# A change to a kernel

A Trainium2 kernel in raw Bass. Each change is traced through the code before it is run; then its result is given, and at the end why.

## The inputs

The reference program's inputs, by name, type and shape:

~~~text
x: float32 [2, 512, 512]
ctx_1024: float32 [2, 1024, 256]
mask_BxS2_bf1: bool [2, 1024]
L0_attn_W_in: float32 [512, 512]
L0_attn_W_out: float32 [512, 512]
L0_attn_log_A: float32 [32, 16]
L0_attn_W_dt: float32 [32, 512]
L0_attn_b_dt: float32 [32]
L0_xattn_Wq: float32 [512, 2048]
L0_xattn_Wk: float32 [256, 1024]
L0_xattn_Wv: float32 [256, 1024]
L0_xattn_Wo: float32 [2048, 512]
L0_ffn_norm1_w: float32 [512]
L0_ffn_norm2_w: float32 [512]
L0_ffn_wq: float32 [512, 2048]
L0_ffn_wk: float32 [512, 512]
L0_ffn_wv: float32 [512, 512]
L0_ffn_wo: float32 [2048, 512]
L0_ffn_gate_w: float32 [512, 8]
L0_ffn_w1: float32 [8, 512, 1024]
L0_ffn_w3: float32 [8, 512, 1024]
L0_ffn_w2: float32 [8, 1024, 512]
~~~

## The kernel

This version passes the check below. Parts that the changes do not touch are left out, as marked.

~~~python
from contextlib import ExitStack
import concourse.bass as bass
import numpy as np
from concourse import mybir
F32 = mybir.dt.float32
F16 = mybir.dt.float16
U8 = mybir.dt.uint8
U32 = mybir.dt.uint32
I32 = mybir.dt.int32
ALU = mybir.AluOpType
ACT = mybir.ActivationFunctionType
AX_X = mybir.AxisListType.X
P = 128
B, S, D = 2, 512, 512
T = B * S
NT = T // P
# ... lines 17 to 23 left out
SCORE_SCALE = float(1.0 / np.sqrt(HD))
E, F = 8, 1024
# ... lines 26 to 31 stand in the diff
        return
    eng.wait_ge(sem, count)
# ... lines 34 to 39 left out
    def sem(name):
        held.append(nc.alloc_semaphore(name=name))
        return held[-1]
# ... lines 43 to 49 left out
        wait, blocks, _, _ = jobs[n]
# ... lines 51 to 53 left out
        for src, off, rows, cols in blocks:
# ... lines 55 to 65 left out
def phase_ssm(nc, X, XT, CT, x, ctxt, mask, W_in, W_out, log_A, W_dt, b_dt, consts, rope_in, weights, fetch, spare, wide, first):
    identF, causal, maskb, flag, ropeC, ropeS, zeros = consts
    WPraw, WP, wp_arrived = weights
    with ExitStack() as st:
        sem = phase_semaphores(nc, st)
        def sb(name, shape, dt):
            return st.enter_context(nc.sbuf_tensor(name, shape, dt))
        def pb(name, shape):
            return st.enter_context(nc.psum_tensor(name, shape, F32))
        H = 32
# ... lines 76 to 107 left out
        bank = [pb(f"bank{i}", [P, 512]) for i in range(8)]
# ... lines 109 to 111 left out
        x_in = [sem(f"x_in{b}") for b in range(B)]
# ... lines 113 to 126 left out
        dt_done, dt_hi, dt_lo, spread, dec_done = (sem("dt_done"), sem("dt_hi"), sem("dt_lo"), sem("spread"),
                                                   sem("dec_done"))
# ... lines 129 to 134 left out
        whole = lambda ap: ap[:, :]
# ... lines 136 to 150 left out
        tr_pe, tr_act, tr_dve, tr_lo = split_banks(nc, sem, jobs, bank[4:8], identF, "first")
# ... lines 152 to 470 left out
def phase_norm(nc, name, X, identF, XT=None, norm_w=None, layer=True, out=None, keep=None,
               rows=None, fetch=(), landed=()):
    with ExitStack() as st:
        sem = phase_semaphores(nc, st)
        def sb(n, shape, dt):
            return st.enter_context(nc.sbuf_tensor(f"{name}_{n}", shape, dt))
# ... lines 477 to 486 left out
        XR = 4 if rows is None else NT
        xw = sb("xw", [P, 4, D], F32) if rows is None else rows
        bank = [st.enter_context(nc.psum_tensor(f"{name}_bank{i}", [P, 512], F32)) for i in range(4)]
# ... lines 490 to 592 left out
    arrived = nc.alloc_semaphore(name=f"{name}_first_in")
# ... lines 594 to 602 left out
def attention(nc, name, X, XT, KVT, identF, weights, Wq, Wk, Wv, Wo, kv_heads, groups, keys, mask_of, flag, rope, ready=False, tail=None,
# ... lines 604 to 609 left out
    causal = rope is not None
# ... lines 611 to 643 left out
    def slot_jobs(h, j, first, last, late=None):
# ... lines 645 to 654 left out
    with ExitStack() as st:
        sem = phase_semaphores(nc, st)
        def sb(n, shape, dt):
            return st.enter_context(nc.sbuf_tensor(f"{name}_{n}", shape, dt))
# ... lines 659 to 750 left out
        def width(t):
            return (t + 1) * P if causal else keys
# ... lines 753 to 1209 left out
        def _(dve):
# ... lines 1211 to 1365 left out
            if tail is not None:
                norm_dve(dve, 6)
# ... lines 1368 to 1374 stand in the diff
        def sb(n, shape, dt):
            return st.enter_context(nc.sbuf_tensor(f"route_{n}", shape, dt))
        idf = sb("idf", [P, NT, 8], F32)
# ... lines 1378 to 1397 stand in the diff
        @block.sync
        def _(sp):
            dst, src, landed = w2_load
            sp.dma_start(dst, src).then_inc(landed, 16)
        @block.gpsimd
# ... lines 1403 to 1410 stand in the diff
            nc.gpsimd.affine_select(out=earlier[:], in_=zero[:], compare_op=ALU.is_ge, fill=1.0, base=0,
# ... lines 1412 to 1417 stand in the diff
        @block.tensor
        def _(pe):
            pe.wait_ge(picks_done, 1)
            pe.wait_ge(mats_done, 2)
            nc.tensor.matmul(psR[:, 0:NT * E], earlier16[:], picks[:].rearrange("p t e -> p (t e)"), start=True, stop=False)
# ... lines 1423 to 1435 left out
        def _(dve):
            steps = [0]
            def chained(ins):
                steps[0] += 1
                ins.then_inc(chain, 1)
                dve.wait_ge(chain, steps[0])
# ... lines 1442 to 1448 stand in the diff
            chained(last)
            nc.vector.tensor_tensor(picks[:], onehot[:, 0], onehot[:, 1], ALU.add).then_inc(picks_done, 1)
            nc.vector.tensor_tensor(firstf[:], onehot[:, 0, :, 0], onehot[:, 1, :, 0], ALU.add).then_inc(chain, 1)
            steps[0] += 1
            dve.wait_ge(ex_done, 1)
            chained(nc.vector.tensor_scalar(ex1[:], ex[:], 1.0, None, ALU.add))
            chained(nc.vector.reciprocal(p12[:, 0, :], ex1[:]))
            chained(nc.vector.tensor_tensor(p12[:, 1, :], ex[:], p12[:, 0, :], ALU.mult))
            dve.wait_ge(rank_ready, 1)
# ... lines 1458 to 1474 stand in the diff
        def sb(n, shape, dt):
            return st.enter_context(nc.sbuf_tensor(f"rmoe_{n}", shape, dt))
        def pb(n):
            return st.enter_context(nc.psum_tensor(f"rmoe_{n}", [P, 512], F32))
        XR = X2[:, 0:CTL, :]
        YR = X2[:, CTL:2 * CTL, :]
# ... lines 1481 to 1488 stand in the diff
        mv = sb("mv", [P, NT, 2], F32)
# ... lines 1490 to 1492 left out
        psG = [pb(f"psG{i}") for i in range(2)]
        psU = [pb(f"psU{i}") for i in range(2)]
        psY = [pb(f"psY{i}") for i in range(2)]
        psT = [pb(f"psT{i}") for i in range(2)]
        first_bank = psT + psY
# ... lines 1498 to 1505 stand in the diff
        YH = halves_of(YR).rearrange("p (r l d) -> p r l d", r=CTL, l=2)
        negm, shift = sb("negm", [P, NT], F32), sb("shift", [P, NT], F32)
        Y1, Y2 = XW, XT[:].rearrange("p l k t -> p (l k t)").bitcast(F32).rearrange("p (t d) -> p t d", d=D)
        scattered, x_in = sem("scattered"), sem("x_in")
        w13_in, w2_in, w13_hi, w13_done, w2_hi, w2_done = (
            sem("w13_in"), sem("w2_in"), sem("w13_hi"), sem("w13_done"), sem("w2_hi"), sem("w2_done"))
        tr_ready, tr_hi, tr_lo = sem("tr_ready"), sem("tr_hi"), sem("tr_lo")
        pad_zeroed, turned, sp_passed = sem("pad_zeroed"), sem("turned"), sem("sp_passed")
        up_ready, silu_done, h_done, h_hi, h_lo = (
            sem("up_ready"), sem("silu_done"), sem("h_done"), sem("h_hi"), sem("h_lo"))
        down_ready, y_copied = sem("down_ready"), sem("y_copied")
        y_stored = [sem(f"y_stored{r}") for r in range(CTL)]
        gathered = [sem(f"gathered{t}") for t in range(NT)]
        chosen_done, y_hi, y_lo, part_ready = sem("chosen_done"), sem("y_hi"), sem("y_lo"), sem("part_ready")
# ... lines 1520 to 1526 stand in the diff
            sem("half_done"), sem("stats_done"), sem("mv_done"), sem("ve_done"), sem("rstd_done"), sem("ln_done"),
# ... lines 1528 to 1579 stand in the diff
                sp.dma_start(out[i // TPB, (i % TPB) * P:(i % TPB + 1) * P, :], X[:, i, :]).then_inc(out_done, 16)
            sp.wait_ge(out_done, 16 * NT)
        @block.gpsimd
        def _(pool):
            pool.wait_ge(slots_done, 1)
            for t in range(NT):
                for k in range(2):
                    pool.indirect_dma_start(out=XG, out_offset=bass.IndirectOffsetOnAxis(ap=slots[:, k, t:t + 1], axis=0),
                                            in_=XPF[:, t, :], in_offset=None).then_inc(scattered, 16)
# ... lines 1589 to 1600 stand in the diff
                    pool.indirect_dma_start(out=dst[:, t, :], out_offset=None, in_=YG,
                                            in_offset=bass.IndirectOffsetOnAxis(ap=slots[:, k, t:t + 1], axis=0)
                                            ).then_inc(gathered[t], 16)
            for i in range(NT):
                pool.wait_ge(mv_done, i + 1)
                nc.gpsimd.tensor_scalar(ve[:, i:i + 1], mv[:, i, 1:2], EPS, 1.0, ALU.add, ALU.mult).then_inc(ve_done, 1)
                nc.gpsimd.tensor_scalar(negm[:, i:i + 1], mv[:, i, 0:1], -1.0, 1.0, ALU.mult, ALU.mult).then_inc(negm_done, 1)
# ... lines 1608 to 1610 left out
                pool.wait_ge(negm_done, i + 1)
# ... lines 1612 to 1647 stand in the diff
                for t in range(1, NT if last_e else 0):
                    own_part(t)
            def own_part(t):
                if t == NT - 1:
                    pe.wait_ge(added, 1)
                if t == 0:
                    pe.wait_ge(h_done, E * FC)
                pe.wait_ge(spread_in[t], 16)
# ... lines 1656 to 1663 stand in the diff
                w = min(CAP, (t + 1) * P)
                pe.wait_ge(picked_done, n + 1)
                for k in range(DC):
                    for hx in range(2):
                        last = nc.tensor.matmul(first_bank[k][:, 0:w], XP[:, t, hx, k * P:(k + 1) * P], picked[:, t, 0:w],
# ... lines 1669 to 1673 left out
        def _(act):
            def rows_high():
                for k in range(DC):
                    act.wait_ge(tr_ready, k + 1)
                    nc.scalar.copy(XGT[:, 0, k, 0:CAP], first_bank[k][:, 0:CAP]).then_inc(tr_hi, 1)
# ... lines 1679 to 1705 stand in the diff
            w13_high(w13_pieces[4:8])
            over_experts(act, step)
# ... lines 1708 to 1712 left out
        def _(dve):
            def rows_low():
                for k in range(DC):
                    dve.wait_ge(tr_hi, k + 1)
                    nc.vector.tensor_tensor(XGT[:, 1, k, 0:CAP], first_bank[k][:, 0:CAP], XGT[:, 0, k, 0:CAP],
                                            ALU.subtract).then_inc(tr_lo, 1)
            def w13_low(e, pieces):
                for i in pieces:
                    dst, src = w13_pieces[i]
                    dve.wait_ge(w13_hi, 8 * e + i + 1)
                    nc.vector.tensor_tensor(dst[:, 1], src, dst[:, 0], ALU.subtract).then_inc(w13_done, 1)
            def combine(t):
                dve.wait_ge(gathered[t], 32)
                nc.vector.scalar_tensor_tensor(out=X[:, t, :], in0=Y1[:, t, :], scalar=p12[:, 0, t:t + 1],
                                               in1=X[:, t, :], op0=ALU.mult, op1=ALU.add).then_inc(combined, 1)
# ... lines 1728 to 1744 stand in the diff
                        for t in range(2 * f, 2 * f + 2):
                            nc.vector.tensor_scalar(chosen[:, t, :], row1[:], last_at[:, t:t + 1], None,
                                                    ALU.is_equal).then_inc(chosen_done, 1)
# ... lines 1748 to 1772 stand in the diff
                dve.wait_ge(stats_done, t + 1)
                nc.vector.bn_aggr(mv[:, t, :], stats[:, t, :]).then_inc(mv_done, 1)
            steps = [0]
            def chained(ins):
                steps[0] += 1
                ins.then_inc(chain, 1)
                dve.wait_ge(chain, steps[0])
            for t in reversed(range(NT)):
# ... lines 1781 to 1802 stand in the diff
        def sb(n, shape, dt):
# ... lines 1804 to 1809 stand in the diff
        psG = [pb(f"psG{i}", [P, 512]) for i in range(2)]
        psU = [pb(f"psU{i}", [P, 512]) for i in range(2)]
        psY = [pb(f"psY{i}", [P, 512]) for i in range(2)]
        s = lambda n: sem(f"moe_{n}")
        pool_passed = s("pool_passed")
        w13_in, w2_in = s("w13_in"), s("w2_in")
# ... lines 1816 to 1821 stand in the diff
            emit(0, True, False)
            with eng.Fori(1, E - 1) as e:
                emit(e, False, False)
            emit(E - 1, False, True)
        @block.sync
        def _(sp):
            def load(e):
                wait_from(sp, w13_done, e * 8)
                for i, w in enumerate((w1, w3)):
                    sp.dma_start(W13raw[:, i, :, :], w[bass.ds(e, 1)].rearrange("o (k p) f -> p (o k) f", p=P)).then_inc(w13_in, 16)
# ... lines 1832 to 1839 left out
        def _(pool):
            def split_w13(e, i):
                at = (i // 2, slice((i % 2) * 512, (i % 2) * 512 + 512))
# ... lines 1843 to 1915 left out
        def _(dve):
            def expert_steps(e, first, last):
                for q in range(UP):
                    n = e * UP + q
                    dve.wait_ge(silu_done, n + 1)
                    wait_from(dve, h_split, n - 3)
                    nc.vector.tensor_tensor(HF[q % 4][:], psU[q % 2][:, :], SG[q % 2][:], ALU.mult).then_inc(h_done, 1)
                for t in range(NT):
                    dve.wait_ge(down_ready, e * NT + t + 1)
# ... lines 1925 to 1930 stand in the diff
                  gate_w, w1, w3, w2, rope_in, XG, YG, out):
    with ExitStack() as st:
        def sb(name, shape, dt):
            return st.enter_context(nc.sbuf_tensor(name, shape, dt))
        X = sb("X", [P, NT, D], F32)
        XT = sb("XT", [P, 2, DC, T], F16)
        identF = sb("identF", [P, P], F32)
        causal = sb("causal", [P, S], F32)
        flag = sb("flag", [P, B], F32)
        ropeC = sb("ropeC", [P, S], F32)
        ropeS = sb("ropeS", [P, S], F32)
# ... lines 1942 to 1950 stand in the diff
        first = sb("first", [P, 2 * DC * F], F32)[:]
        XW, XPF = wide[:, 0], wide[:, 1]
        XP = XPF.rearrange("p t d -> p (t d)").bitcast(F16).rearrange("p (t l d) -> p t l d", l=2, d=D)
        W13raw = first.rearrange("p (i k f) -> p i k f", i=2, k=DC)
# ... lines 1955 to 1960 left out
        lg = sb("lg", [P, NT, E], F32)
        top = sb("top", [P, NT, 8], F32)
        idx = sb("idx", [P, NT, 8], U32)
        arrived = [nc.alloc_semaphore(name=f"first_{w}_in") for w in ("w13", "w2")]
        next_loads = [(W13raw[:, i, k, :], w[0, k * P:(k + 1) * P, :], arrived[0])
                      for i, w in enumerate((w1, w3)) for k in range(DC)]
        with ExitStack() as cross:
            CT = cross.enter_context(nc.sbuf_tensor("CT", [P, 2, DCTX // P, B * S2], F16))
            maskb = cross.enter_context(nc.sbuf_tensor("maskb", [P, B, S2], F32))
# ... lines 1970 to 1972 left out
            attention(nc, "xa", X, XT, CT, identF, weights, xWq, xWk, xWv, xWo, 8, 2, S2,
                      lambda b, t: maskb[:, b, :], flag, None, ready=True, turned=wide,
                      tail=(norm1_w, X2, (own_raw, own_split, own_in), own_loads, own_wo[:, 0, :], kept))
        attention(nc, "sa", X, XT, XT, identF, (own_raw, own_split, own_in), wq, wk, wv, wo, 4, 4, S,
                  lambda b, t: causal[:, S - (t + 1) * P:S], None, (ropeC, ropeS), ready=True, clear=cleared, wo_raw=own_wo,
                  turned=wide[:, :, TPB:, :],
                  route=(norm2_w, XW, XP, gate_w, lg, top, idx, next_loads, zeroed, 16 * len(cleared), kept))
# ... lines 1980 to 2000 stand in the diff
    ang = inv[:, None] * np.arange(S, dtype=np.float32)[None, :]
# ... lines 2002 to 2025 left out
~~~

## The check

Each version is built for the chip and then run in the instruction-level simulator with its race detector on. The run must end, and the outputs must be finite and agree with the reference within bounds. A version can fail by a data race, a semaphore race, a deadlock, NaN or inf, wrong values, a read of memory that it has not written, or a refusal by the build. The simulator fills memory that was never written with NaN and refuses most reads of bytes that still belong to an earlier tile. The race detector takes semaphore waits and drains, with what follows from them, as order. Queue order serves between TensorE's matmuls and transposes, except in the row-tile case below; on another engine it does not order a compute instruction's write after an earlier compute instruction's read, whatever the distance. It also counts as data races, when nothing orders them, two engines on one PSUM bank and 32-partition quadrant, reads included; two matmuls from different row tiles of one tiling mode into one bank and quadrant; and two Pool instructions in which different Q7 cores both read or both write the same 16 partitions, the cores being counted from each operand's start partition. A wait on an engine's compute instruction covers its earlier compute instructions. Most reads of SBUF or PSUM bytes last written under another tensor's name are refused, padding included.

## Change 1, to the kernel above

~~~diff
--- before.py
+++ after.py
@@ -26,6 +26,13 @@
 FC = F // P
 CAP = 352
 CTL = -(-CAP // P)
+CAPS = (352, 352, 336, 304, 288, 272, 256, 240)
+FIRST_ROW = tuple(sum(CAPS[:p]) for p in range(E))
+TILES = tuple(-(-c // P) for c in CAPS)
+TILES_BEFORE = tuple(sum(TILES[:p]) for p in range(E + 1))
+ROWS = sum(CAPS)
+PINNED = 16384.0
+LAST = E - 1
 PAIRS = ((0, 0), (0, 1), (1, 0))
 def wait_from(eng, sem, count):
     if isinstance(count, int) and count <= 0:
@@ -1368,7 +1375,8 @@
                 norm_dve(dve, 7)
 def w13_split_pieces(W13, W13raw):
     return [(W13[:, :, :, k, c:c + F // 2], W13raw[:, :, k, c:c + F // 2]) for c in (0, F // 2) for k in range(DC)]
-def phase_route(nc, W13raw, W13, W2raw, w2_load, arrived, lg, top, idx, wts, p12, onehot, rank, row1, first_at, over):
+def phase_route(nc, W13raw, W13, W2raw, w2_load, arrived, lg, top, idx, p12, onehot, rank, row1, first_at,
+                expert, row_of, counts, over):
     with ExitStack() as st:
         named = phase_semaphores(nc, st)
         sem = lambda n: named(f"route_{n}")
@@ -1378,20 +1386,22 @@
         dlt = sb("dlt", [P, NT], F32)
         ex = sb("ex", [P, NT], F32)
         ex1 = sb("ex1", [P, NT], F32)
-        expert = sb("expert", [P, E], F32)
-        base = sb("base", [P, E], F32)
         picks = sb("picks", [P, NT, E], F16)
-        part = sb("part", [P, 2, NT, E], F32)
         firstf = sb("firstf", [P, NT], F32)
-        counts = sb("counts", [P, 1], F32)
+        pin = sb("pin", [P, E], F32)
+        limit = sb("limit", [P, E], F32)
+        more = sb("more", [P, E, E], F32)
+        above = sb("above", [P, E], F32)
+        excess = sb("excess", [P, E], F32)
+        most = sb("most", [P, 1], F32)
         zero = sb("zero", [P, P], F32)
         earlier = sb("earlier", [P, P], F32)
         earlier16 = sb("earlier16", [P, P], F16)
         ones16 = sb("ones16", [P, P], F16)
         psR = st.enter_context(nc.psum_tensor("route_psR", [P, 512], F32))
         psC = st.enter_context(nc.psum_tensor("route_psC", [P, 512], F32))
-        iota_done, zero_done, tri_done, mats_done, row_done = (
-            sem("iota_done"), sem("zero_done"), sem("tri_done"), sem("mats_done"), sem("row_done"))
+        iota_done, zero_done, tri_done, mats_done, row_done, tables_done = (
+            sem("iota_done"), sem("zero_done"), sem("tri_done"), sem("mats_done"), sem("row_done"), sem("tables_done"))
         dlt_done, ex_done, chain = sem("dlt_done"), sem("ex_done"), sem("chain")
         picks_done, rank_ready, counts_ready = sem("picks_done"), sem("rank_ready"), sem("counts_ready")
         block = st.enter_context(nc.Block())
@@ -1403,8 +1413,6 @@
         def _(pool):
             nc.gpsimd.iota(expert[:], pattern=[[1, E]], base=0, channel_multiplier=0,
                            allow_small_or_imprecise_dtypes=True).then_inc(iota_done, 1)
-            nc.gpsimd.iota(base[:], pattern=[[CAP, E]], base=0, channel_multiplier=0,
-                           allow_small_or_imprecise_dtypes=True).then_inc(iota_done, 1)
             nc.gpsimd.memset(ones16[:], 1.0).then_inc(mats_done, 1)
             nc.gpsimd.memset(zero[:], 0.0).then_inc(zero_done, 1)
             pool.wait_ge(zero_done, 1)
@@ -1412,6 +1420,12 @@
                                     pattern=[[-1, P]], channel_multiplier=1).then_inc(tri_done, 1)
             pool.wait_ge(tri_done, 1)
             nc.gpsimd.tensor_copy(earlier16[:], earlier[:]).then_inc(mats_done, 1)
+            nc.gpsimd.memset(pin[:, 0:1], PINNED).then_inc(tables_done, 1)
+            nc.gpsimd.memset(pin[:, 1:E], 0.0).then_inc(tables_done, 1)
+            for p in range(E):
+                nc.gpsimd.memset(limit[:, p:p + 1], CAPS[p] + (0.0 if p else PINNED)).then_inc(tables_done, 1)
+            for p in range(E):
+                nc.gpsimd.memset(row_of[:, p:p + 1], float(FIRST_ROW[p])).then_inc(tables_done, 1)
             nc.gpsimd.iota(row1[:], pattern=[[1, CTL * P]], base=1, channel_multiplier=0,
                            allow_small_or_imprecise_dtypes=True).then_inc(row_done, 1)
             pool.wait_ge(row_done, 1)
@@ -1442,7 +1456,7 @@
             wide = [P, NT, E]
             nc.vector.tensor_tensor(dlt[:], top[:, :, 1], top[:, :, 0], ALU.subtract).then_inc(dlt_done, 1)
             chained(nc.vector.tensor_copy(idf[:], idx[:]))
-            dve.wait_ge(iota_done, 2)
+            dve.wait_ge(iota_done, 1)
             for k in range(2):
                 last = nc.vector.tensor_tensor(onehot[:, k], expert[:].unsqueeze(1).broadcast_to(wide),
                                                idf[:, :, k:k + 1].broadcast_to(wide), ALU.is_equal)
@@ -1458,17 +1472,19 @@
             chained(nc.vector.scalar_tensor_tensor(
                 out=first_at[:], in0=psR[:, 0:NT * E].rearrange("p (t e) -> p t e", e=E)[:, :, 0], scalar=1.0, in1=firstf[:],
                 op0=ALU.add, op1=ALU.mult))
+            chained(nc.vector.tensor_copy(rank[:], psR[:, 0:NT * E].rearrange("p (t e) -> p t e", e=E)))
+            dve.wait_ge(tables_done, 2 + 2 * E)
             dve.wait_ge(counts_ready, 1)
-            chained(nc.vector.tensor_reduce(counts[:], psC[:, 0:E], AX_X, ALU.max))
-            chained(nc.vector.tensor_scalar(over[:], counts[:], float(CAP), None, ALU.is_gt))
-            chained(nc.vector.tensor_tensor(rank[:], psR[:, 0:NT * E].rearrange("p (t e) -> p t e", e=E),
-                                            base[:].unsqueeze(1).broadcast_to(wide), ALU.add))
-            for k in range(2):
-                last = nc.vector.tensor_tensor(part[:, k], onehot[:, k], p12[:, k, :].unsqueeze(2).broadcast_to(wide), ALU.mult)
-            chained(last)
-            chained(nc.vector.tensor_tensor(wts[:], part[:, 0], part[:, 1], ALU.add))
-def phase_moe_routed(nc, X, X2, XT, XW, XPF, XP, XG, YG, identF, w1, w3, w2, W13raw, W13, W2raw, W2, p12, wts, onehot,
-                     rank, row1, first_at, arrived, spare, out):
+            square = [P, E, E]
+            chained(nc.vector.tensor_tensor(counts[:], psC[:, 0:E], pin[:], ALU.add))
+            chained(nc.vector.tensor_tensor(more[:], counts[:].unsqueeze(1).broadcast_to(square),
+                                            limit[:].unsqueeze(2).broadcast_to(square), ALU.is_gt))
+            chained(nc.vector.tensor_reduce(above[:], more[:], AX_X, ALU.add))
+            chained(nc.vector.tensor_tensor(excess[:], above[:], expert[:], ALU.subtract))
+            chained(nc.vector.tensor_reduce(most[:], excess[:], AX_X, ALU.max))
+            chained(nc.vector.tensor_scalar(over[:], most[:], 0.0, None, ALU.is_gt))
+def phase_moe_routed(nc, X, X2, XT, XW, XPF, XP, XG, YG, identF, w1, w3, w2, W13raw, W13, W2raw, W2, p12, onehot,
+                     rank, row1, first_at, expert, row_of, counts, arrived, spare, out):
     with ExitStack() as st:
         named = phase_semaphores(nc, st)
         sem = lambda n: named(f"rmoe_{n}")
@@ -1481,8 +1497,7 @@
         halves_of = lambda ap: ap.rearrange("p r d -> p (r d)").bitcast(F16)
         XR16 = halves_of(XR).rearrange("p (r c) -> p r c", r=CTL)
         XGT = sb("XGT", [P, 2, DC, CTL * P], F16)
-        SG = [r[:, 0:CAP] for r in spare[0:2]]
-        HF = [r[:, 0:CAP] for r in spare[2:4]]
+        SG, HF = spare[0:2], spare[2:4]
         HT = sb("HT", [P, 2, FC, CAP], F16)
         picked = HT[:, 0]
         stats = sb("stats", [P, NT, 6], F32)
@@ -1498,8 +1513,21 @@
         slots = sb("slots", [P, 2, NT], U32)
         slotf = sb("slotf", [P, 2, NT], F32)
         part = sb("part", [P, 2, NT, E], F32)
-        lastf = sb("lastf", [P, NT], F32)
+        highest = sb("highest", [P, NT], F32)
         last_at = sb("last_at", [P, NT], F32)
+        last_part = sb("last_part", [P, 2, NT], F32)
+        last_wt = sb("last_wt", [P, NT], F32)
+        key = sb("key", [P, E], F32)
+        more = sb("more", [P, E, E], F32)
+        place = sb("place", [P, E], F32)
+        at_place = sb("at_place", [P, E, E], F32)
+        picked_row = sb("picked_row", [P, E, E], F32)
+        base = sb("base", [P, E], F32)
+        named_at = sb("named_at", [P, E, E], F32)
+        order = sb("order", [P, E], F32)
+        order32 = sb("order32", [P, E], I32)
+        folded = X2[:, 2 * CTL, :]
+        tail_pairs = X2[:, 2 * CTL + 1, :].bitcast(F16).rearrange("p (f c) -> p f c", f=FC)
         xp_space = XPF.rearrange("p t d -> p (t d)").bitcast(F16)
         chosen = xp_space[:, 0:NT * CTL * P].rearrange("p (t c) -> p t c", t=NT)
         spread = xp_space[:, NT * CTL * P:2 * NT * CTL * P].rearrange("p (r t) -> p r t", r=CTL)
@@ -1520,7 +1548,7 @@
         spread_in = [sem(f"spread_in{t}") for t in range(NT)]
         negm_done, shift_done = sem("negm_done"), sem("shift_done")
         part_bank = [psG[0], psG[1], psU[0], psU[1], psT[0], psT[1], psY[1], psG[0]]
-        reach = [min(CTL, t + 1) for t in range(NT)]
+        reach = [min(TILES[LAST], t + 1) for t in range(NT)]
         picked_done, chain, slots_done, x_added = sem("picked_done"), sem("chain"), sem("slots_done"), sem("x_added")
         combined, added = sem("combined"), sem("added")
         half_done, stats_done, mv_done, ve_done, rstd_done, ln_done, out_done = (
@@ -1528,52 +1556,64 @@
             sem("out_done"))
         w13_pieces = w13_split_pieces(W13, W13raw)
         w2_pieces = [(W2[:, :, i, :], W2raw[:, i, :]) for i in range(FC)]
-        xg_v, yg_v = (g.rearrange("(e c) d -> e c d", c=CAP) for g in (XG, YG))
-        def width(r):
-            return min(P, CAP - r * P)
+        order_done, folded_done = sem("order_done"), sem("folded_done")
+        FOLD = P // 2
+        def width(p, r):
+            return min(P, CAPS[p] - r * P)
+        def packs(p, r):
+            return r == 2 and width(p, r) <= FOLD
+        def folds_before(p):
+            return sum(folds(q) for q in range(p))
+        def folds(p):
+            return TILES[p] > 2 and packs(p, 2)
+        def x_loads(p):
+            return (CAPS[p] >= P) + (CAPS[p] % P > 0)
         block = st.enter_context(nc.Block())
         def over_experts(eng, emit):
-            emit(0, True, False)
-            with eng.Fori(1, E - 1) as e:
-                emit(e, False, False)
-            emit(E - 1, False, True)
+            for p in range(E):
+                emit(p, p == 0, p == LAST)
         @block.sync
         def _(sp):
-            def load_rows(e):
-                wait_from(sp, turned, 16 * CTL * (e - 1))
-                whole = CAP // P
-                sp.dma_start(XR[:, 0:whole, :], xg_v[bass.ds(e, 1), 0:whole * P].rearrange(
-                    "o (r p) d -> p (o r) d", p=P)).then_inc(x_in, 16)
-                sp.dma_start(XR[0:CAP % P, whole, :], xg_v[bass.ds(e, 1), whole * P:CAP].rearrange(
-                    "o p d -> p (o d)")).then_inc(x_in, 16)
-            def turn_rows(e):
-                sp.wait_ge(x_in, 32 * (e + 1))
-                sp.wait_ge(up_ready, FC * (e + 1))
+            def load_rows(p):
+                wait_from(sp, turned, 16 * (TILES_BEFORE[p] - TILES[0]))
+                whole, at, rest = CAPS[p] // P, FIRST_ROW[p], CAPS[p] % P
+                sp.dma_start(XR[:, 0:whole, :], XG[at:at + whole * P, :].rearrange(
+                    "(r p) d -> p r d", p=P)).then_inc(x_in, 16)
+                if rest:
+                    sp.dma_start(XR[0:rest, whole, :], XG[at + whole * P:at + CAPS[p], :]).then_inc(x_in, 16)
+            def turn_rows(p):
+                sp.wait_ge(x_in, 16 * sum(x_loads(q) for q in range(1, p + 1)))
+                sp.wait_ge(up_ready, FC * p)
                 stand_apart(sp, sp_passed)
-                for r in range(CTL):
+                for r in range(TILES[p]):
                     sp.dma_start_transpose(out=XGT[:, :, :, r * P:(r + 1) * P].rearrange("p l k t -> p (l k) t"),
                                            in_=XR16[:, r, :]).then_inc(turned, 16)
-            def step(e, first, last):
+            def step(p, first, last):
                 if not last:
-                    sp.wait_ge(w13_done, 8 * (e + 1))
+                    sp.wait_ge(w13_done, 8 * (p + 1))
+                    if first:
+                        sp.wait_ge(order_done, 1)
+                        named.extend(sp.value_load(order32[0:1, q:q + 1], min_val=0, max_val=E - 1) for q in range(1, E))
                     for i, w in enumerate((w1, w3)):
-                        sp.dma_start(W13raw[:, i, :, :], w[bass.ds(e + 1, 1)].rearrange("o (k p) f -> p (o k) f", p=P)).then_inc(w13_in, 16)
+                        sp.dma_start(W13raw[:, i, :, :], w[bass.ds(named[p], 1)].rearrange("o (k p) f -> p (o k) f", p=P)).then_inc(w13_in, 16)
                     if first:
                         sp.wait_ge(scattered, 16 * 2 * NT)
                         sp.wait_ge(pad_zeroed, 1)
-                    load_rows(e + 1)
-                    sp.wait_ge(w2_done, FC * (e + 1))
-                    sp.dma_start(W2raw[:], w2[bass.ds(e + 1, 1)].rearrange("o (k p) d -> p (o k) d", p=P)).then_inc(w2_in, 16)
-                    turn_rows(e)
+                    load_rows(p + 1)
+                    sp.wait_ge(w2_done, FC * (p + 1))
+                    sp.dma_start(W2raw[:], w2[bass.ds(named[p], 1)].rearrange("o (k p) d -> p (o k) d", p=P)).then_inc(w2_in, 16)
+                    turn_rows(p + 1)
                 if last:
                     for t in range(NT):
                         sp.wait_ge(chosen_done, t + 1)
                         stand_apart(sp, sp_passed)
                         sp.dma_start_transpose(out=spread[:, :, t * P:(t + 1) * P],
                                                in_=chosen[:, t, :]).then_inc(spread_in[t], 16)
-                for r in range(0 if last else CTL):
-                    sp.wait_ge(y_copied, CTL * e + r + 1)
-                    sp.dma_start(yg_v[bass.ds(e, 1), r * P:r * P + width(r)].rearrange("o p d -> p (o d)"), YR[0:width(r), r, :]).then_inc(y_stored[r], 16)
+                for r in range(0 if last else TILES[p]):
+                    at = FIRST_ROW[p] + r * P
+                    sp.wait_ge(y_copied, TILES_BEFORE[p] + r + 1)
+                    sp.dma_start(YG[at:at + width(p, r), :], YR[0:width(p, r), r, :]).then_inc(y_stored[r], 16)
+            named = []
             over_experts(sp, step)
             for i in range(NT):
                 sp.wait_ge(ln_done, i + 1)
@@ -1589,12 +1629,13 @@
             for i in range(NT):
                 nc.gpsimd.tensor_tensor(X[:, i, :], X[:, i, :], X2[:, i, :], ALU.add).then_inc(x_added, 1)
             pool.wait_ge(x_added, NT)
-            nc.gpsimd.memset(XR16[CAP % P:P, CTL - 1, :], 0.0).then_inc(pad_zeroed, 1)
-            pool.wait_ge(pad_zeroed, 1)
+            nc.gpsimd.memset(XR16[CAPS[1] % P:P, CTL - 1, :], 0.0).then_inc(pad_zeroed, 1)
+            nc.gpsimd.memset(tail_pairs, 0.0).then_inc(pad_zeroed, 1)
+            pool.wait_ge(pad_zeroed, 2)
             nc.gpsimd.memset(half[:], -0.5).then_inc(half_done, 1)
             pool.wait_ge(half_done, 1)
             for r in range(CTL):
-                pool.wait_ge(y_stored[r], 16 * (E - 1))
+                pool.wait_ge(y_stored[r], 16 * sum(TILES[p] > r for p in range(LAST)))
             pool.wait_ge(scattered, 16 * 2 * NT)
             for t in range(NT):
                 for k, dst in enumerate((Y1, Y2)):
@@ -1612,36 +1653,40 @@
                 nc.gpsimd.tensor_tensor(shift[:, i:i + 1], negm[:, i:i + 1], rstd[:, i:i + 1], ALU.mult).then_inc(shift_done, 1)
         @block.tensor
         def _(pe):
-            def step(e, first, last_e):
+            def step(p, first, last_e):
+                c = CAPS[p]
                 if first:
                     pe.wait_ge(tr_lo, DC)
                 else:
-                    pe.wait_ge(turned, 16 * CTL * e)
+                    pe.wait_ge(turned, 16 * (TILES_BEFORE[p + 1] - TILES[0]))
                 for f in range(FC):
-                    n = e * FC + f
+                    n = p * FC + f
                     if f % (FC // 2) == 0:
-                        pe.wait_ge(w13_done, 8 * e + (8 if f else 4))
+                        pe.wait_ge(w13_done, 8 * p + (8 if f else 4))
                     wait_from(pe, h_done, n - 1)
                     for w, bank in ((0, psG), (1, psU)):
                         for i, (hw, hx) in enumerate(PAIRS):
                             for k in range(DC):
-                                last = nc.tensor.matmul(bank[f % 2][:, 0:CAP], W13[:, hw, w, k, f * P:(f + 1) * P],
-                                                        XGT[:, hx, k, 0:CAP], start=(i + k == 0),
+                                last = nc.tensor.matmul(bank[f % 2][:, 0:c], W13[:, hw, w, k, f * P:(f + 1) * P],
+                                                        XGT[:, hx, k, 0:c], start=(i + k == 0),
                                                         stop=(i == 2 and k == DC - 1))
                     last.then_inc(up_ready, 1)
-                for r in range(CTL):
+                for r in range(TILES[p]):
                     y = r % 2
-                    wait_from(pe, y_copied, e * CTL + (min(r, 1) if last_e else r) - 1 if r else e * CTL)
-                    if last_e and r == 2:
-                        pe.wait_ge(y_lo, 1)
-                    w = width(r)
+                    wait_from(pe, y_copied, TILES_BEFORE[p] + max(r - 1, 0))
+                    w = width(p, r)
                     for k in range(FC):
                         if r == 0:
-                            pe.wait_ge(w2_done, e * FC + k + 1)
-                            pe.wait_ge(h_lo, e * FC + k + 1)
-                        for i, (hh, hw) in enumerate(PAIRS):
-                            last = nc.tensor.matmul(psY[y][0:w, :], HT[:, hh, k, r * P:r * P + w], W2[:, hw, k, :],
-                                                    start=(i + k == 0), stop=(i == 2 and k == FC - 1))
+                            pe.wait_ge(w2_done, p * FC + k + 1)
+                            pe.wait_ge(h_lo, p * FC + k + 1)
+                        if packs(p, r):
+                            for hw in range(2):
+                                last = nc.tensor.matmul(psY[y][:, :], tail_pairs[:, k, :], W2[:, hw, k, :],
+                                                        start=(hw + k == 0), stop=(hw == 1 and k == FC - 1))
+                        else:
+                            for i, (hh, hw) in enumerate(PAIRS):
+                                last = nc.tensor.matmul(psY[y][0:w, :], HT[:, hh, k, r * P:r * P + w], W2[:, hw, k, :],
+                                                        start=(i + k == 0), stop=(i == 2 and k == FC - 1))
                     last.then_inc(down_ready, 1)
                     if last_e and r == 1:
                         own_part(0)
@@ -1656,8 +1701,8 @@
                 for r in range(reach[t]):
                     pe.wait_ge(y_lo, r + 1)
                     for l in range(2):
-                        last = nc.tensor.matmul(part_bank[t][:, :], spread[0:width(r), r, t * P:(t + 1) * P],
-                                                YH[0:width(r), r, l, :], start=(r + l == 0),
+                        last = nc.tensor.matmul(part_bank[t][:, :], spread[0:width(LAST, r), r, t * P:(t + 1) * P],
+                                                YH[0:width(LAST, r), r, l, :], start=(r + l == 0),
                                                 stop=(r == reach[t] - 1 and l == 1))
                 last.then_inc(part_ready, 1)
             for n, t in enumerate(reversed(range(NT))):
@@ -1679,27 +1724,34 @@
             def w13_high(pieces):
                 for dst, src in pieces:
                     nc.scalar.copy(dst[:, 0], src).then_inc(w13_hi, 1)
-            def step(e, first, last):
+            def step(p, first, last):
                 if first:
                     act.wait_ge(arrived[1], 16)
                 else:
-                    act.wait_ge(w2_in, 16 * e)
-                wait_from(act, down_ready, CTL * e)
+                    act.wait_ge(w2_in, 16 * p)
+                wait_from(act, down_ready, TILES_BEFORE[p])
+                c = CAPS[p]
                 for f in range(FC):
-                    n = e * FC + f
+                    n = p * FC + f
                     act.wait_ge(up_ready, n + 1)
-                    nc.scalar.activation(SG[f % 2], psG[f % 2][:, 0:CAP], ACT.Silu).then_inc(silu_done, 1)
+                    nc.scalar.activation(SG[f % 2][:, 0:c], psG[f % 2][:, 0:c], ACT.Silu).then_inc(silu_done, 1)
                     dst, src = w2_pieces[f]
                     nc.scalar.copy(dst[:, 0], src).then_inc(w2_hi, 1)
                     act.wait_ge(h_done, n + 1)
-                    nc.scalar.copy(HT[:, 0, f, :], HF[f % 2]).then_inc(h_hi, 1)
+                    if folds(p):
+                        if folds_before(p) + f == 0:
+                            act.wait_ge(pad_zeroed, 2)
+                        nc.scalar.copy(HT[:, 0, f, 0:2 * P], HF[f % 2][:, 0:2 * P])
+                        nc.scalar.copy(tail_pairs[:, f, 0:c - 2 * P], HF[f % 2][:, 2 * P:c]).then_inc(h_hi, 1)
+                    else:
+                        nc.scalar.copy(HT[:, 0, f, 0:c], HF[f % 2][:, 0:c]).then_inc(h_hi, 1)
                 if not last:
-                    act.wait_ge(w13_in, 32 * (e + 1))
+                    act.wait_ge(w13_in, 32 * (p + 1))
                     w13_high(w13_pieces)
-                for r in range(CTL if last else 0):
-                    act.wait_ge(down_ready, CTL * e + r + 1)
-                    act.wait_ge(y_stored[r], 16 * e)
-                    nc.scalar.copy(YH[0:width(r), r, 0, :], psY[r % 2][0:width(r), :]).then_inc(y_hi, 1)
+                for r in range(TILES[p] if last else 0):
+                    act.wait_ge(down_ready, TILES_BEFORE[p] + r + 1)
+                    act.wait_ge(y_stored[r], 16 * sum(TILES[q] > r for q in range(p)))
+                    nc.scalar.copy(YH[0:width(p, r), r, 0, :], psY[r % 2][0:width(p, r), :]).then_inc(y_hi, 1)
             act.wait_ge(arrived[0], 16 * 2 * DC)
             w13_high(w13_pieces[0:4])
             rows_high()
@@ -1728,17 +1780,25 @@
                 dve.wait_ge(combined, 2 * t + 1)
                 nc.vector.scalar_tensor_tensor(out=X[:, t, :], in0=Y2[:, t, :], scalar=p12[:, 1, t:t + 1],
                                                in1=X[:, t, :], op0=ALU.mult, op1=ALU.add).then_inc(combined, 1)
-            def step(e, first, last):
+            def step(p, first, last):
+                c = CAPS[p]
                 for f in range(FC):
-                    n = e * FC + f
+                    n = p * FC + f
                     dve.wait_ge(silu_done, n + 1)
                     wait_from(dve, h_lo, n - 1)
-                    nc.vector.tensor_tensor(HF[f % 2], psU[f % 2][:, 0:CAP], SG[f % 2], ALU.mult).then_inc(h_done, 1)
+                    nc.vector.tensor_tensor(HF[f % 2][:, 0:c], psU[f % 2][:, 0:c], SG[f % 2][:, 0:c], ALU.mult).then_inc(h_done, 1)
                     dst, src = w2_pieces[f]
                     dve.wait_ge(w2_hi, n + 1)
                     nc.vector.tensor_tensor(dst[:, 1], src, dst[:, 0], ALU.subtract).then_inc(w2_done, 1)
                     dve.wait_ge(h_hi, n + 1)
-                    nc.vector.tensor_tensor(HT[:, 1, f, :], HF[f % 2], HT[:, 0, f, :], ALU.subtract).then_inc(h_lo, 1)
+                    if folds(p):
+                        nc.vector.tensor_tensor(HT[:, 1, f, 0:2 * P], HF[f % 2][:, 0:2 * P], HT[:, 0, f, 0:2 * P],
+                                                ALU.subtract)
+                        nc.vector.tensor_tensor(tail_pairs[:, f, FOLD:FOLD + c - 2 * P], HF[f % 2][:, 2 * P:c],
+                                                tail_pairs[:, f, 0:c - 2 * P], ALU.subtract).then_inc(h_lo, 1)
+                    else:
+                        nc.vector.tensor_tensor(HT[:, 1, f, 0:c], HF[f % 2][:, 0:c], HT[:, 0, f, 0:c],
+                                                ALU.subtract).then_inc(h_lo, 1)
                     if last and f < NT // 2:
                         if f == 0:
                             dve.wait_ge(scattered, 16 * 2 * NT)
@@ -1748,25 +1808,33 @@
                     if last and f >= FC // 2:
                         for t in range(2 * f - FC, 2 * f - FC + 2):
                             combine(t)
-                for r in range(CTL):
-                    if not last:
-                        w13_low(e + 1, range(3 * r, min(3 * r + 3, 8)))
+                for r in range(TILES[p]):
                     if last:
                         dve.wait_ge(y_hi, r + 1)
-                        nc.vector.tensor_tensor(YH[0:width(r), r, 1, :], psY[r % 2][0:width(r), :],
-                                                YH[0:width(r), r, 0, :], ALU.subtract).then_inc(y_lo, 1)
+                        nc.vector.tensor_tensor(YH[0:width(p, r), r, 1, :], psY[r % 2][0:width(p, r), :],
+                                                YH[0:width(p, r), r, 0, :], ALU.subtract).then_inc(y_lo, 1)
                         if r:
                             finish_rows(r - 1)
                         continue
-                    dve.wait_ge(down_ready, CTL * e + r + 1)
-                    wait_from(dve, y_stored[r], 16 * e)
+                    w13_low(p + 1, range(3 * r, 8 if r == TILES[p] - 1 else 3 * r + 3))
+                    dve.wait_ge(down_ready, TILES_BEFORE[p] + r + 1)
+                    wait_from(dve, y_stored[r], 16 * sum(TILES[q] > r for q in range(p)))
                     if first and r == 0:
                         dve.wait_ge(x_added, NT)
-                    nc.vector.tensor_copy(YR[0:width(r), r, :], psY[r % 2][0:width(r), :]).then_inc(y_copied, 1)
+                    w = width(p, r)
+                    if packs(p, r):
+                        i = folds_before(p)
+                        dve.wait_ge(y_copied, TILES_BEFORE[p] + r)
+                        nc.vector.tensor_copy(folded[0:w, :], psY[r % 2][FOLD:FOLD + w, :]).then_inc(folded_done, 1)
+                        dve.wait_ge(folded_done, i + 1)
+                        nc.vector.tensor_tensor(YR[0:w, r, :], psY[r % 2][0:w, :], folded[0:w, :],
+                                                ALU.add).then_inc(y_copied, 1)
+                    else:
+                        nc.vector.tensor_copy(YR[0:w, r, :], psY[r % 2][0:w, :]).then_inc(y_copied, 1)
             def finish_rows(t):
                 dve.wait_ge(part_ready, t + 1)
                 dve.wait_ge(combined, 2 * t + 2)
-                nc.vector.scalar_tensor_tensor(out=X[:, t, :], in0=part_bank[t][:, :], scalar=wts[:, t, E - 1:E],
+                nc.vector.scalar_tensor_tensor(out=X[:, t, :], in0=part_bank[t][:, :], scalar=last_wt[:, t:t + 1],
                                                in1=X[:, t, :], op0=ALU.mult, op1=ALU.add).then_inc(added, 1)
                 dve.wait_ge(added, t + 1)
                 nc.vector.bn_stats(stats[:, t, :], X[:, t, :]).then_inc(stats_done, 1)
@@ -1781,22 +1849,39 @@
                 w = min(CAP, (t + 1) * P)
                 nc.vector.tensor_scalar(picked[:, t, 0:w], row1[:, 0:w], first_at[:, t:t + 1], None,
                                         ALU.is_equal).then_inc(picked_done, 1)
+            square, rows = [P, E, E], [P, NT, E]
+            chained(nc.vector.scalar_tensor_tensor(out=key[:], in0=counts[:], scalar=float(2 * E), in1=expert[:],
+                                                   op0=ALU.mult, op1=ALU.subtract))
+            chained(nc.vector.tensor_tensor(more[:], key[:].unsqueeze(1).broadcast_to(square),
+                                            key[:].unsqueeze(2).broadcast_to(square), ALU.is_gt))
+            chained(nc.vector.tensor_reduce(place[:], more[:], AX_X, ALU.add))
+            chained(nc.vector.tensor_tensor(at_place[:], expert[:].unsqueeze(1).broadcast_to(square),
+                                            place[:].unsqueeze(2).broadcast_to(square), ALU.is_equal))
+            chained(nc.vector.tensor_tensor(picked_row[:], at_place[:], row_of[:].unsqueeze(1).broadcast_to(square), ALU.mult))
+            chained(nc.vector.tensor_reduce(base[:], picked_row[:], AX_X, ALU.add))
+            chained(nc.vector.tensor_tensor(rank[:], rank[:], base[:].unsqueeze(1).broadcast_to(rows), ALU.add))
             for k in range(2):
                 last = nc.vector.tensor_tensor(part[:, k], onehot[:, k], rank[:], ALU.mult)
             chained(last)
             chained(nc.vector.tensor_reduce(slotf[:], part[:], AX_X, ALU.add))
             nc.vector.tensor_copy(slots[:], slotf[:]).then_inc(slots_done, 1)
-            first_row = float((E - 1) * CAP)
-            chained(nc.vector.tensor_tensor(lastf[:], onehot[:, 0, :, E - 1], onehot[:, 1, :, E - 1], ALU.add))
-            chained(nc.vector.scalar_tensor_tensor(out=last_at[:], in0=rank[:, :, E - 1], scalar=1.0 - first_row,
-                                                   in1=lastf[:], op0=ALU.add, op1=ALU.mult))
+            chained(nc.vector.tensor_tensor(named_at[:], at_place[:].rearrange("p e q -> p q e"),
+                                            expert[:].unsqueeze(1).broadcast_to(square), ALU.mult))
+            chained(nc.vector.tensor_reduce(order[:], named_at[:], AX_X, ALU.add))
+            nc.vector.tensor_copy(order32[:], order[:]).then_inc(order_done, 1)
             w13_low(0, range(4))
             rows_low()
             w13_low(0, range(4, 8))
+            last_row = float(FIRST_ROW[LAST])
+            chained(nc.vector.tensor_tensor(highest[:], slotf[:, 0, :], slotf[:, 1, :], ALU.max))
+            chained(nc.vector.tensor_scalar(last_at[:], highest[:], 1.0 - last_row, None, ALU.add))
+            chained(nc.vector.scalar_tensor_tensor(out=last_part[:], in0=slotf[:], scalar=last_row, in1=p12[:],
+                                                   op0=ALU.is_ge, op1=ALU.mult))
+            chained(nc.vector.tensor_tensor(last_wt[:], last_part[:, 0, :], last_part[:, 1, :], ALU.add))
             over_experts(dve, step)
-            for t in range(CTL - 1, NT):
+            for t in range(TILES[LAST] - 1, NT):
                 finish_rows(t)
-def phase_moe_dense(nc, X, X2, XT, wts, w1, w3, w2, W13raw, W13, W2raw, W2, scratch,
+def phase_moe_dense(nc, X, X2, XT, p12, onehot, w1, w3, w2, W13raw, W13, W2raw, W2, scratch,
                     arrived):
     with ExitStack() as st:
         sem = phase_semaphores(nc, st)
@@ -1804,6 +1889,7 @@
             return st.enter_context(nc.sbuf_tensor(f"moe_{n}", shape, dt))
         def pb(n, shape):
             return st.enter_context(nc.psum_tensor(f"moe_{n}", shape, F32))
+        wts, part = sb("wts", [P, NT, E], F32), sb("part", [P, 2, NT, E], F32)
         SG = [sb(f"SG{i}", [P, S], F32) for i in range(2)]
         HF = [sb(f"HF{i}", [P, S], F32) for i in range(4)]
         HT = [r.rearrange("p t d -> p (t d)").bitcast(F16).rearrange("p (f t) -> p f t", f=FC) for r in scratch]
@@ -1816,6 +1902,7 @@
         w13_hi, w13_done, w2_hi, w2_done = s("w13_hi"), s("w13_done"), s("w2_hi"), s("w2_done")
         up_ready, silu_done, h_done, h_hi, h_split = s("up_ready"), s("silu_done"), s("h_done"), s("h_hi"), s("h_split")
         down_ready, added, x_added = s("down_ready"), s("added"), s("x_added")
+        part_done, wts_done = s("part_done"), s("wts_done")
         UP = B * FC
         block = st.enter_context(nc.Block())
         def over_experts(eng, emit):
@@ -1925,6 +2012,12 @@
                     wait_from(dve, added, (e - 1) * NT + t + 1)
                     nc.vector.scalar_tensor_tensor(out=X[:, t, :], in0=psY[t % 2][:, :], scalar=wts[:, t, bass.ds(e, 1)],
                                                    in1=X[:, t, :], op0=ALU.mult, op1=ALU.add).then_inc(added, 1)
+            for k in range(2):
+                nc.vector.tensor_tensor(part[:, k], onehot[:, k], p12[:, k, :].unsqueeze(2).broadcast_to([P, NT, E]),
+                                        ALU.mult).then_inc(part_done, 1)
+            dve.wait_ge(part_done, 2)
+            nc.vector.tensor_tensor(wts[:], part[:, 0], part[:, 1], ALU.add).then_inc(wts_done, 1)
+            dve.wait_ge(wts_done, 1)
             dve.wait_ge(x_added, NT)
             over_experts(dve, expert_steps)
 def decoder_layer(nc, x, ctxt, mask, W_in, W_out, log_A, W_dt, b_dt, xWq, xWk, xWv, xWo, norm1_w, norm2_w, wq, wk, wv, wo,
@@ -1942,9 +2035,9 @@
         zeros = sb("zeros", [P, D], F32)
         zeroed, kept = nc.alloc_semaphore(name="zeroed"), nc.alloc_semaphore(name="kept")
         xg = XG.rearrange("(n p r) d -> n p r d", p=P, r=2)
-        cleared = [(xg[i], zeros[:].unsqueeze(1).broadcast_to([P, 2, D]), zeroed) for i in range(E * CAP // (2 * P))]
-        for r in range(CTL):
-            at, w = (E - 1) * CAP + r * P, min(P, CAP - r * P)
+        cleared = [(xg[i], zeros[:].unsqueeze(1).broadcast_to([P, 2, D]), zeroed) for i in range(-(-ROWS // (2 * P)))]
+        for r in range(TILES[LAST]):
+            at, w = FIRST_ROW[LAST] + r * P, min(P, CAPS[LAST] - r * P)
             cleared.append((YG[at:at + w, :], zeros[0:w, :], zeroed))
         X2 = sb("X2", [P, NT, D], F32)[:]
         wide = sb("wide", [P, 2, NT, D], F32)[:]
@@ -1980,21 +2073,21 @@
         W13 = sb("W13", [P, 2, 2, DC, F], F16)
         W2raw = sb("W2raw", [P, FC, D], F32)
         W2 = sb("W2", [P, 2, FC, D], F16)
-        wts = sb("wts", [P, NT, E], F32)
         p12 = sb("p12", [P, 2, NT], F32)
         onehot = sb("onehot", [P, 2, NT, E], F32)
         rank = sb("rank", [P, NT, E], F32)
         row1 = sb("row1", [P, CTL * P], F32)
         first_at = sb("first_at", [P, NT], F32)
+        expert, row_of, counts = (sb(n, [P, E], F32) for n in ("expert", "row_of", "counts"))
         over = sb("over", [P, 1], I32)
         phase_route(nc, W13raw, W13, W2raw, (W2raw[:], w2[0].rearrange("(k p) d -> p k d", p=P), arrived[1]), arrived, lg,
-                    top, idx, wts, p12, onehot, rank, row1, first_at, over)
+                    top, idx, p12, onehot, rank, row1, first_at, expert, row_of, counts, over)
         overfull = nc.values_load(over[0:1, 0:1], min_val=0, max_val=1)
         with nc.If(overfull < 1):
-            phase_moe_routed(nc, X, X2, XT, XW, XPF, XP, XG, YG, identF, w1, w3, w2, W13raw, W13, W2raw, W2, p12, wts,
-                             onehot, rank, row1, first_at, arrived, (ropeC, ropeS, causal, zeros), out)
+            phase_moe_routed(nc, X, X2, XT, XW, XPF, XP, XG, YG, identF, w1, w3, w2, W13raw, W13, W2raw, W2, p12,
+                             onehot, rank, row1, first_at, expert, row_of, counts, arrived, (ropeC, ropeS, causal, zeros), out)
         with nc.Else():
-            phase_moe_dense(nc, X, X2, XT, wts, w1, w3, w2, W13raw, W13, W2raw, W2, (XW, X2), arrived)
+            phase_moe_dense(nc, X, X2, XT, p12, onehot, w1, w3, w2, W13raw, W13, W2raw, W2, (XW, X2), arrived)
             phase_norm(nc, "n4", X, identF, out=out)
 def rope_tables():
     inv = (1.0 / np.float32(1e6) ** (np.arange(0, HD, 2, dtype=np.float32) / np.float32(HD))).astype(np.float32)
~~~

### Trace

1. The hunks, in order.
- Constants: CAPS; FIRST_ROW = 0, 352, 704, 1040, 1344, 1632, 1904, 2160; TILES = 3,3,3,3,3,3,2,2; TILES_BEFORE = 0,3,6,9,12,15,18,20,22; ROWS = 2400.
- phase_route: `base`, `part` and `wts` leave; `pin`, `limit`, `more`, `above`, `excess`, `most` and `tables_done` enter. One iota goes and 18 Pool memsets come. `rank` is copied from psR, and `over` is computed anew.
- phase_moe_routed: SG and HF unsliced; small DVE tiles; `folded` = X2[:, 6], `tail_pairs` = X2[:, 7]; `reach`; `order_done`, `folded_done`; expert loop unrolled.
- SP: per-place rows, `value_load` of `order32`, counts on `turned`, `x_in`, `y_copied`.
- Pool: a second memset on `pad_zeroed`; `y_stored` counts.
- PE, ACT, DVE: width c; packed third tile through `tail_pairs`, psY[0] and `folded`; ordering chain; `last_wt`.
- Dense phase: local `wts` and `part`, `part_done`, `wts_done`.
- decoder_layer: the `cleared` list, new tiles, call arguments.

2. Clearing. `range(-(-2400 // 256))` gives 10 blocks, rows 0 to 2559, which covers 2400. The XG declaration is left out; the old list cleared 11 blocks of the same view, so 10 fit. YG is cleared over rows 2160 to 2287 and 2288 to 2399. The wait uses `16 * len(cleared)` and follows the list.

3. Route tables. `tables_done` gets 2 + 8 + 8 = 18 increments, and DVE waits for `2 + 2 * E` = 18. `iota_done` has one increment and a wait of 1. All these memsets start at partition 0, so the same Q7 core serves the same partitions in each. Every new DVE operation is chained. `above[p] > p` means more than p experts exceed CAPS[p]; the pin keeps expert 0 at place 0. Whether `over` is 0 depends on the data: 2048 picks against 2400 rows, a mean of 256 per expert.

4. Ordering chain. The largest `key` is about (16384 + 1024) × 16, below 2^24, and subtracting `expert` breaks ties. `place`, `base` and `order` are permutation sums. `last_at` = highest − 2159 is at least 1 only for rows of place 7, and `row1` starts at 1. `is_ge` 2160 selects that token's weight. SP loads `order32` after `sp.wait_ge(order_done, 1)`. `named[p]` holds place p + 1, which is the expert being prefetched. `named = []` is local to the SP function, so the outer `sem` lambda keeps its own binding.

5. SP counts. `x_loads` is 2 for places 1 to 5, 1 for place 6 (256 rows, rest 0) and 2 for place 7. The waits on `x_in` run 32, 64, 96, 128, 160, 176, 208 and match the DMAs. `turned` gains 48 for each of places 1 to 5, then 32 and 32. PE waits 16 × (6 − 3) = 48 at p = 1 and 16 × (22 − 3) = 304 at p = 7, and 240 + 64 = 304. `load_rows(7)` waits 16 × 17 = 272, all earlier transposes. Are stale partitions of XR unwritten? Place 1 fills tile 2 on partitions 0 to 95 and the pad memset fills 96 to 127; later, narrower loads leave finite rows beyond column c.

6. Store counts. `y_stored[0]` and `[1]` reach 16 × 7 = 112 and `[2]` reaches 16 × 6 = 96; Pool's sums give the same values. `y_copied` totals 20. At p = 7 PE waits 20 + max(r − 1, 0) = 20 for both tiles, which is reachable. At p = 3, r = 2 it waits 10, the copy out of psY[0] at r = 0. The removed `y_lo` wait belonged to r = 2 of the last expert, a tile that no longer exists.

7. Folding. Third-tile widths are 96, 96, 80, 48, 32, 16, so `folds` holds for p = 3, 4, 5. `tail_pairs` is 1024 F16 split as 8 × 128. ACT writes columns 0:48 and DVE writes 64:112 at p = 3. At p = 4 columns 32:48 are stale but finite, and they feed output partitions that are never read. ACT's rewrite at p = 4 follows `wait_from(act, down_ready, 12)`, which covers PE's reads; its `h_done` wait covers DVE's earlier reads. The first ACT write waits `pad_zeroed` 2, and PE inherits that order through `h_hi` and `h_lo`. Is `folded` overwritten under the earlier add? At p = 4 `dve.wait_ge(y_copied, 14)` lies beyond the add's increment, number 12. The add takes one PSUM input and one SBUF input, both from partition 0.

8. Last place. `reach` = 1,2,2,…; `finish_rows(0)` runs at r = 1 and the tail loop starts at t = 1. `own_part(6)` writes psY[1] after `pe.wait_ge(y_lo, 2)`, which follows both the ACT and the DVE read of that bank. `w13_low` with two tiles covers pieces 0 to 2 and 3 to 7, all eight.

9. The new Pool neighbour. The printed sequence is:
`pool.wait_ge(x_added, NT)`
`nc.gpsimd.memset(XR16[CAPS[1] % P:P, CTL - 1, :], 0.0).then_inc(pad_zeroed, 1)`
`nc.gpsimd.memset(tail_pairs, 0.0).then_inc(pad_zeroed, 1)`
`pool.wait_ge(pad_zeroed, 2)`
The first operand starts at partition 352 % 128 = 96. Counted from that start, core 0 writes partitions 96 to 111 and core 1 writes 112 to 127. The second operand starts at partition 0, so cores 6 and 7 write those same partitions, in the same tensor X2. The bytes differ (tile 2 against tile 7). The check's rule, however, speaks of different cores writing the same 16 partitions, and names no overlap of bytes. Does anything order the two? The Trainium skill, GPSIMD Engine Reference, states that consecutive Pool instructions are no barrier between cores. The old code fenced the offset memset on both sides: `x_added` before it, and `pool.wait_ge(pad_zeroed, 1)` before the unrelated memset of `half`. The change puts a full-partition write inside that fence, and the only Pool wait comes after both memsets. This pair meets the rule's description on every schedule of the routed path.

10. `sp.wait_ge(pad_zeroed, 1)` now faces two increments, both from Pool's queue. SP needs only the first memset, because it loads XR[0:96, 2] and transposes the tile.

11. Dense path. `part` is written, `part_done` reaches 2, `wts` is written, and `wts_done` is awaited before the first read; `onehot` and `p12` come from the route phase under their own names. SBUF growth in either phase is about 1.5 KiB at most, and the total cannot be formed.

12. Forecast. The counts in steps 5 to 8 agree, so no deadlock is expected, and no unwritten read was found. A build refusal over the seven register loads or over space is not shown by any printed line. The fault expected first is the pair of unordered Pool memsets in step 9, a data race early in the routed phase, before any expert output. A pass would need the data to take the dense branch, or the Pool rule to require overlapping bytes.

Verdict before the run: it fails with a data race (chance of passing: 20 in 100).

### Result

The version failed with a data race.

~~~text
RaceCondition: Serialization hazard (Pool instruction with Q7 core 0 writing SBUF partitions 96-111 then Pool instruction with Q7 core 6 writing SBUF partitions 96-111): the earlier instruction is Pool instruction #561 and engine Pool is only synchronized with Pool instructions through #560 when the current instruction issues; two Q7 cores both reading, or both writing, the same 16 SBUF partitions at the same time can corrupt data and hang the Pool engine (seen on trn2 hardware). Make the Pool engine wait for the earlier instruction's completion before it issues the current one.
Earlier instruction:
I-10986 :  PL Memset wait:S[rmoe_x_added]>=8 out=[dt.float16@X2_set+788480:[[8192, 32], [1, 1024]]] mode=Const constant=0  update:S[rmoe_pad_zeroed]++1
Current instruction:
I-10987 :  PL Memset out=[dt.float16@X2_set+7168:[[8192, 128], [1, 1024]]] mode=Const constant=0  update:S[rmoe_pad_zeroed]++1
~~~

## Trying a fix

Step 9 found it: #561 is the `XR16` memset from partition 96, whose core 0 writes 96-111; the next instruction is the `tail_pairs` memset, whose core 6 writes them too. A repair can supply a Pool wait on `pad_zeroed` between the two.

~~~diff
--- before.py
+++ after.py
@@ -1631,4 +1631,5 @@
             pool.wait_ge(x_added, NT)
             nc.gpsimd.memset(XR16[CAPS[1] % P:P, CTL - 1, :], 0.0).then_inc(pad_zeroed, 1)
+            pool.wait_ge(pad_zeroed, 1)
             nc.gpsimd.memset(tail_pairs, 0.0).then_inc(pad_zeroed, 1)
             pool.wait_ge(pad_zeroed, 2)
~~~

The wait makes Pool finish the offset memset before it issues the full-partition one, and the wait for 2 still guards `half`. No count or space changes and no deadlock arises. The remaining risk is a later fault in folding, register loads or data-dependent capacity that the early stop hid. Chance of passing: 76 in 100.

The patched version passed the check.

The run confirms that the wait clears the reported pair and that no second fault stops the check; the patched version was not run on a chip. The patch cures the fault: the second memset now issues only after the first has completed. It gives up the overlap of those two memsets and no part of the change. Writing the `tail_pairs` memset first, with a wait before the `XR16` one, would also fence the pair, but SP's wait for 1 would then have to become 2.

## Why change 1 failed

The check's rule decides the case: two different Q7 cores must not both write the same 16 partitions unordered, whatever the bytes. In the passing kernel the offset memset was followed at once by `pool.wait_ge(pad_zeroed, 1)`; the change moved that fence behind a second memset. The message says that such an overlap can corrupt data and hang Pool on trn2. This kernel was not run on a chip.

The trace in hindsight. Step 9 decided it. The result settles the doubt of steps 9 and 12: the Pool rule needs no overlapping bytes. No ambiguity was reported on `sp.wait_ge(pad_zeroed, 1)`, which the patched version keeps. Step 2 rested on the left-out XG declaration, and the check accepted the patched version with the new clear list. Step 3 left the value of `over` to the data; the failing run reached the routed memsets, so there the dense branch was not taken. Step 11 could not form the space total; both versions got past the build with the new tiles. Step 12 found no unwritten read, but no step weighed the gather's source `in_=YG`, of which the printed stores and clears now write only rows 0 to 2399. The patched version leaves that source as it is, and its run reported nothing there.

To carry over. When a Pool instruction is added beside another whose operand starts at a different partition, count the Q7 cores from each start partition. Where different cores both read or both write the same 16 partitions, check that a wait on the first one's completion stands between the two, even if the bytes are disjoint.
